# A change to a kernel

A Trainium2 kernel in raw Bass for eight cores. Each change is traced through the code before it is run; then its result is given, and at the end why.

## The inputs

The reference program's inputs, by name, type and shape, before any split over the cores:

~~~text
L0_attn_x: float32 [4, 4096, 1024]
L0_attn_wq: float32 [1024, 1024]
L0_attn_wk: float32 [256, 1024]
L0_attn_wv: float32 [256, 1024]
L0_attn_wo: float32 [1024, 1024]
L0_attn_q_norm_w: float32 [64]
L0_attn_k_norm_w: float32 [64]
L0_ffn_W_r: float32 [1024, 1024]
L0_ffn_W_k: float32 [1024, 1024]
L0_ffn_W_v: float32 [1024, 1024]
L0_ffn_mu_r: float32 [1024]
L0_ffn_mu_k: float32 [1024]
~~~

## The kernel

This version passes the check below. Parts that the changes do not touch are left out, as marked.

~~~python
import numpy as np
import concourse.bass as bass
import concourse.mybir as mybir
from concourse.bass_utils import run_bass_kernel_spmd
F32 = mybir.dt.float32
AF = mybir.ActivationFunctionType
ALU = mybir.AluOpType
AX = mybir.AxisListType
D = 1024
NCH = 8
NH = 16
B, L = 4, 4096
CORE_T = 2048
HALO = 16
TILE = 512
NT = CORE_T // TILE
KW = TILE + HALO
VW = TILE + 32
QB = 32
KB = 48
NPAIR = TILE // (2 * QB)
NEG = -1e30
NB = 11
SEG = 7
SLOTS = NB * SEG
NRING = 10
J_KV, J_Q, J_K, J_R, J_V, J_O = 0, 1, 3, 5, 7, 9
FIRST = {"xn": 0, "xk": 21, "xr": 35, "ka": 49, "o": 63}
TIDX = {"xn": 0, "xk": 1, "xr": 2, "ka": 3, "o": 4}
SEG_RAW = {0: 0, 2: 1, 5: 3}
SEG_S = {1: 2, 3: 3, 4: 1, 6: 4}
S_SEG = {1: 4, 2: 1, 3: 3, 4: 6}
def _mask(first):
    sl = np.array([2.0 ** (-0.5 * (h + 1)) for h in range(NH)], dtype=np.float64)
    m = np.full((4, QB, 2, 2, 2, KB), NEG, dtype=np.float64)
    for g in range(4):
        for par in range(2):
            for b in range(2):
                for i in range(QB):
                    for sub in range(2):
                        for j in range(i, i + 17):
                            if first and sub == 0 and j < 16:
                                continue
                            m[g, i, par, b, sub, j] = sl[4 * g + 2 * b + par] * (j - i - 16)
    return m.astype(np.float32).reshape(128, 8 * KB)
def _consts():
    c = {}
    c["ident"] = np.eye(128, dtype=np.float32)
    sel = np.zeros((128, 3 * 32), dtype=np.float32)
    selT = np.zeros((128, 3 * 128), dtype=np.float32)
    blk = np.zeros((128, 128), dtype=np.float32)
    for p in range(128):
        par = p // 64
        for a in range(3):
            sel[p, 32 * a + 2 * a + par] = 1.0 / 64.0
            for g in range(4):
                selT[32 * g + 2 * a + par, 128 * a + p] = 1.0 if a == 2 else 0.125
        blk[p, 64 * par: 64 * par + 64] = 1.0 / 64.0
    c["sel"], c["selT"], c["blk"] = sel, selT, blk
    return c
def build_program():
    nc = bass.Bass("TRN2", target_bir_lowering=False)
    inp = lambda name, shape: nc.dram_tensor(name, shape, F32, kind="ExternalInput").ap()
    xin = inp("xin", [D, HALO + CORE_T])
    yout = nc.dram_tensor("yout", [D, CORE_T], F32, kind="ExternalOutput").ap()
    w_raw = inp("w_raw", [NB * 4 * 128, 1024])
    w_sum = nc.dram_tensor("w_sum", [NB * 4 * 128, 1024], F32, kind="Internal").ap()
    c_ident = inp("c_ident", [128, 128])
    c_mask0 = inp("c_mask0", [128, 8 * KB])
    c_mask = inp("c_mask", [128, 8 * KB])
    c_sel = inp("c_sel", [128, 96])
    c_selT = inp("c_selT", [128, 384])
    c_blk = inp("c_blk", [128, 128])
    c_qnw = inp("c_qnw", [128, 1])
    c_knw = inp("c_knw", [128, 1])
    c_mur = inp("c_mur", [128, NCH])
    c_muk = inp("c_muk", [128, NCH])
    c_scal = inp("c_scal", [128, 2])
    sb = lambda name, shape: nc.alloc_sbuf_tensor(name, shape, F32).ap()
    pm = lambda name, shape: nc.alloc_psum_tensor(name, shape, F32).ap()
    xbuf = sb("xbuf", [128, NCH * TILE])
    xnbuf = sb("xnbuf", [128, NCH * (TILE + 1)])
    xrbuf = sb("xrbuf", [128, NCH * TILE])
    xkbuf = sb("xkbuf", [128, NCH * TILE])
# ... lines 85 to 97 left out
    pbuf = [sb("p0", [128, 512]), sb("p1", [128, 512])]
    ptbuf = sb("ptbuf", [128, 512])
    nmx = sb("nmx", [128, 8])
    psum_l = sb("psum_l", [128, 16])
    ident = sb("ident", [128, 128])
    sel = sb("sel", [128, 96])
    selT = sb("selT", [128, 384])
    blk = sb("blk", [128, 128])
    onesd = sb("onesd", [128, 128])
    qnw = sb("qnw", [128, 1])
    knw = sb("knw", [128, 1])
    mur = sb("mur", [128, NCH])
    muk = sb("muk", [128, NCH])
    scal = sb("scal", [128, 2])
    xhbuf = sb("xhbuf", [128, NCH * HALO])
    xhsq = sb("xhsq", [128, NCH * HALO])
    htmp = sb("htmp", [128, HALO])
    khsq = sb("khsq", [128, 2 * HALO])
    psA = pm("psA", [128, 512])
    psB = pm("psB", [128, 512])
    psC = pm("psC", [128, 512])
    psX = pm("psX", [128, 1024])
    psY = pm("psY", [128, 512])
    psZ = pm("psZ", [128, 1024])
    EPS_LN = scal[:, 0:1]
    EPS_RM = scal[:, 1:2]
    chunks = lambda b, w: b.rearrange("p (c t) -> p c t", t=w)
    X3 = chunks(xbuf, TILE)
    XNB = chunks(xnbuf, TILE + 1)
    XN = XNB[:, :, 1:TILE + 1]
    XP = XNB[:, :, 0:TILE]
    KA = XN
    XR3 = chunks(xrbuf, TILE)
    XK3 = chunks(xkbuf, TILE)
    Q3 = chunks(qbuf, TILE)
    R3 = chunks(rbuf, TILE)
# ... lines 134 to 138 left out
    XH3 = chunks(xhbuf, HALO)
    XHSQ3 = chunks(xhsq, HALO)
    KHSQ3 = chunks(khsq, HALO)
    xin3 = xin.rearrange("(c p) t -> p c t", p=128)
    yout3 = yout.rearrange("(c p) t -> p c t", p=128)
    SRC = {"xn": XN, "xk": XK3, "xr": XR3, "ka": KA, "o": Q3}
    BCAST = [psX[:, 0:512], psX[:, 512:1024], psY[:, 0:512], psZ[:, 512:1024]]
    stat = pbuf[0][:, 0:512]
    rows = pbuf[0][:, 0:512]
    def source(j):
        return "xn" if j < J_K else "xk" if j < J_R else "xr" if j < J_V else "ka" if j < J_O else "o"
    def out_view(j, m, n):
        if j == J_KV:
            return (K3, VT3)[m][:, :, HALO + 256 * n: HALO + 256 * n + 256]
        buf = Q3 if j < J_K else KA if j < J_R else R3
        c = 4 * m + 2 * ((j - 1) % 2)
        return buf[:, c:c + 2, 256 * n: 256 * n + 256]
# ... lines 156 to 161 left out
    def c11_scalar(t, j):
        return 7 * t + min(j + 1, 7)
    sem = lambda name: nc.semaphore(name).__enter__()
    with nc.Block() as block:
        d_const, d_mask, d_xh, d_y = sem("d_const"), sem("d_mask"), sem("d_xh"), sem("d_y")
        d_x0 = [sem("d_x0_%d" % i) for i in range(4)]
        d_x, d_xres = [sem("d_x0"), sem("d_x1")], [sem("d_xres0"), sem("d_xres1")]
        d_aux = sem("d_aux")
        d_w = [sem("d_w%d" % i) for i in range(NRING)]
        d_st = [sem("d_st%d" % i) for i in range(NRING)]
        t_seg, t_stat, t_halo, t_kvh, t_khms = sem("t_seg"), sem("t_stat"), sem("t_halo"), sem("t_kvh"), sem("t_khms")
        t_vtr, t_krms, t_qrms, t_rb = sem("t_vtr"), sem("t_krms"), sem("t_qrms"), sem("t_rb")
        t_qk, t_tr, t_pv = sem("t_qk"), sem("t_tr"), sem("t_pv")
        v_init, v_sum, v_fold, v_var, v_rstd, v_xm, v_xn = (sem("v_init"), sem("v_sum"), sem("v_fold"), sem("v_var"),
                                                           sem("v_rstd"), sem("v_xm"), sem("v_xn"))
        v_hvar, v_xh, v_kh = sem("v_hvar"), sem("v_xh"), sem("v_kh")
        v_xk, v_xr = sem("v_xk"), sem("v_xr")
        v_t = [sem("v_t%d" % (i + 1)) for i in range(4)]
        v_u2, v_c22a, v_c22, v_c21, v_c12, v_c11 = (sem("v_u2"), sem("v_c22a"), sem("v_c22"), sem("v_c21"),
                                                    sem("v_c12"), sem("v_c11"))
        v_hcopy, v_rrows, v_app = sem("v_hcopy"), sem("v_rrows"), sem("v_app")
# ... lines 183 to 187 left out
        s_v, s_ksq, s_qsq, s_rrows = sem("s_v"), sem("s_ksq"), sem("s_qsq"), sem("s_rrows")
        s_exp, s_pt, s_o = sem("s_exp"), sem("s_pt"), sem("s_o")
        g_stage, g_x = sem("g_stage"), sem("g_x")
        def sync_program(SY):
            for i in range(4):
                SY.dma_start(out=X3[:, 2 * i:2 * i + 2, :],
                             in_=xin3[:, 2 * i:2 * i + 2, HALO:HALO + TILE]).then_inc(d_x0[i], 16)
            def load(o):
                t, j, s = o // SLOTS, (o % SLOTS) // SEG, o % SEG
                if is_sum0(o):
                    return
                p = o - NRING
                if p >= 0:
                    SY.wait_ge(t_seg, p + 1)
                    if p < SLOTS:
                        if p % SEG == 0:
                            SY.wait_ge(v_sum, 4 * (p // SEG) + 3)
                        elif p % SEG in (1, 2):
                            SY.wait_ge(v_sum, 4 * (p // SEG) + 4)
                        if is_sum0(p):
                            SY.wait_ge(d_st[p % NRING], st_count(p))
                if s in SEG_RAW:
                    src = raw_dram(j, SEG_RAW[s])
                else:
                    src = sum_dram(j, SEG_S[s])
                    first = SEG * j + s
                    SY.wait_ge(d_st[first % NRING], st_count(first))
                SY.dma_start(out=opnd(o), in_=src).then_inc(d_w[o % NRING], 16)
            def load_aux(j):
                if j > 0:
                    SY.wait_ge(v_sum, 4 * (j - 1) + 3)
                    SY.wait_ge(t_kvh, 2)
                SY.dma_start(out=aux[:, :], in_=raw_dram(j, 2)).then_inc(d_aux, 16)
            def store_sum(j, i):
                o = SEG * j + S_SEG[i]
                SY.wait_ge(v_sum, 4 * j + i)
                SY.dma_start(out=sum_dram(j, i), in_=opnd(o)).then_inc(d_st[o % NRING], 16)
            def store_y(t, j):
                c = 2 * (j - J_O)
                SY.wait_ge(g_stage, 3 * (4 * t + j - J_V + 1))
                for m in range(2):
                    SY.dma_start(out=yout3[:, 4 * m + c:4 * m + c + 2, TILE * t:TILE * (t + 1)],
                                 in_=R3[:, 4 * m + c:4 * m + c + 2, :]).then_inc(d_y, 16)
            load(0)
            load(2)
            load_aux(0)
            load(5)
            SY.dma_start(out=mask0[:, :], in_=c_mask0[:, :]).then_inc(d_mask, 16)
            SY.dma_start(out=mask[:, :], in_=c_mask[:, :]).then_inc(d_mask, 16)
            load(7)
            for t in range(NT):
                for k in range(SLOTS):
# ... lines 240 to 250 left out
                            if b + 1 < NB:
                                load_aux(b + 1)
                        if s == 2:
                            store_sum(b, 4)
                    if 9 + g < SLOTS * NT and 9 + g != 7:
                        load(9 + g)
                    if k == 2 and t > 0:
                        store_y(t - 1, J_O + 1)
                    if k == 4 and t + 1 < NT:
                        SY.wait_ge(v_xn, 2 * t + 3)
                        for half in range(2):
                            SY.dma_start(out=X3[:, 4 * half:4 * half + 4, :],
                                         in_=xin3[:, 4 * half:4 * half + 4,
                                                  HALO + TILE * (t + 1):HALO + TILE * (t + 2)]).then_inc(d_x[half], 16)
                    if k == 49:
                        SY.wait_ge(t_seg, SLOTS * t + 49)
                        for c in (0, 4, 2, 6):
                            SY.dma_start(out=XR3[:, c:c + 2, :],
# ... lines 269 to 272 left out
            store_y(NT - 1, J_O + 1)
            SY.wait_ge(d_y, 16 * 4 * NT)
        def tensor_program(T):
            def ln_stat(t):
                T.wait_ge(v_fold, 2 * t + 1)
                T.matmul(psX[:, 0:512], onesd[:, :], XK3[:, 4, :], start=True, stop=True)
                T.wait_ge(v_fold, 2 * t + 2)
                T.matmul(psX[:, 512:1024], onesd[:, :], XK3[:, 0, :], start=True, stop=True).then_inc(t_stat, 1)
            def segment(t, k):
                j, s = k // SEG, k % SEG
# ... lines 283 to 290 left out
                if s == 0:
                    bank, mov = A3, src[:, 0:4, 0:256]
                    if name == "xn" and j == J_KV:
                        T.wait_ge(v_xn, 2 * t + 3 if t else 1)
                    elif j == J_K:
                        T.wait_ge(v_xk, 8 * t + 8)
# ... lines 297 to 300 left out
                    elif j == J_O:
                        T.wait_ge(s_o, NPAIR * t + NPAIR)
                    if bi > 0:
                        if 1 <= j <= J_V:
# ... lines 305 to 337 left out
                mm.then_inc(t_seg, 1)
            def qk(t, p):
                if p == 0:
                    T.wait_ge(v_app, 10 * t + 10)
                else:
                    T.wait_ge(v_sub, NPAIR * t + p)
                for sub in range(2):
                    qo = 2 * QB * p + QB * sub
                    for b in range(2):
                        for g in range(4):
                            for par in range(2):
                                col = 512 * par + 128 * b + 64 * sub
                                mm = T.matmul(psX[32 * g:32 * g + 32, col:col + KB],
                                              Q3[64 * par:64 * par + 64, 2 * g + b, qo:qo + QB],
                                              K3[64 * par:64 * par + 64, b, qo:qo + KB], start=True, stop=True,
                                              tile_position=(64 * par, 32 * g))
                mm.then_inc(t_qk, 1)
            def transposes(t, p):
                T.wait_ge(v_norm, NPAIR * t + p + 1)
                T.wait_ge(s_pt, NPAIR * t + p)
                for kv in range(4):
                    tr = T.transpose(psY[:, 128 * kv:128 * kv + 128], pbuf[p % 2][:, 128 * kv:128 * kv + 128],
                                     ident[:, :])
                tr.then_inc(t_tr, 1)
            def pv(t, p):
                T.wait_ge(s_pt, NPAIR * t + p + 1)
                T.wait_ge(s_o, NPAIR * t + p)
                for b in range(2):
                    for sub in range(2):
                        for par in range(2):
                            out = psZ[64 * par:64 * par + 64, 512 * sub:512 * sub + 256].rearrange(
                                "p (g b q) -> p g b q", g=4, b=2)[:, :, b, :]
                            vc = 256 * p + 128 * b + 64 * par
                            mm = T.matmul(out, vbuf[64 * sub:64 * sub + KB, vc:vc + 64],
                                          ptbuf[64 * sub:64 * sub + KB, 256 * par + 128 * b:256 * par + 128 * b + 128],
                                          start=True, stop=True, tile_position=(64 * sub, 64 * par))
                mm.then_inc(t_pv, 1)
            def rms_rows(ci, a, group, first, last):
                return T.matmul(psZ[32 * group:32 * group + 32, 0:512], sel[:, 32 * a:32 * a + 32], R3[:, ci, :],
                                start=first, stop=last, tile_position=(0, 32 * group), skip_group_check=True)
            def rms_bcast(group, a, out):
                return T.matmul(out, selT[32 * group:32 * group + 32, 128 * a:128 * a + 128],
                                rows[32 * group:32 * group + 32, :], start=True, stop=True,
                                tile_position=(32 * group, 0))
            def kv_halo(m):
                for co in range(2):
                    for ci in range(NCH):
                        w = (opnd(0) if ci < 4 else opnd(2)) if m == 0 else (aux if ci < 4 else opnd(5))
                        cc = 256 * (ci % 4) + 128 * co
                        mm = T.matmul(psZ[:, HALO * (2 * m + co):HALO * (2 * m + co) + HALO], w[:, cc:cc + 128],
                                      XH3[:, ci, :], start=(ci == 0), stop=(ci == NCH - 1))
                mm.then_inc(t_kvh, 1)
# ... lines 390 to 396 left out
            mm.then_inc(t_halo, 1)
            ln_stat(0)
            T.wait_ge(v_xh, 1)
            T.wait_ge(d_w[0], w_count(0))
            T.wait_ge(d_w[2], w_count(2))
            kv_halo(0)
            T.wait_ge(d_const, 16 * 9)
            for t in range(NT):
                for k in range(SLOTS):
                    if t == 0 and k == 1:
                        T.wait_ge(d_aux, 16)
                        T.wait_ge(d_w[5], w_count(5))
                        kv_halo(1)
                    if t == 0 and k == 2:
                        T.wait_ge(s_khsq, 1)
                        T.matmul(psZ[:, 64:96], blk[:, :], khsq[:, :], start=True, stop=True).then_inc(t_khms, 1)
                    if k == 9:
                        T.wait_ge(v_c21, NB * t + 1)
# ... lines 415 to 420 left out
                        for p in range(NPAIR):
                            for b in range(2):
                                col = 256 * (p % 4) + 128 * b
                                for sub in range(2):
                                    ko = 2 * QB * p + QB * sub
                                    tr = T.matmul((psX, psZ)[p // 4][64 * sub:64 * sub + 64, col:col + 128],
                                                  VT3[:, b, ko:ko + 64], ident[:, :], start=True, stop=True,
                                                  tile_position=(0, 64 * sub))
                        tr.then_inc(t_vtr, 1)
                    if k == 11:
                        T.wait_ge(s_v, t + 1)
                        T.wait_ge(s_ksq, t + 1)
                        rms_rows(6, 2, 0, True, False)
                        rms_rows(7, 2, 1, True, False).then_inc(t_krms, 1)
                    if k == 17:
                        T.wait_ge(s_qsq, 4 * t + 2)
                        for group, ci in enumerate((0, 1, 4, 5)):
                            rms_rows(ci, 0, group, group >= 2, False)
                    if k == 23:
                        T.wait_ge(s_qsq, 4 * t + 4)
                        for group, ci in enumerate((2, 3, 6, 7)):
                            mm = rms_rows(ci, 1, group, False, True)
                        mm.then_inc(t_qrms, 1)
                    if k == 25:
                        T.wait_ge(v_rrows, t + 1)
                        T.wait_ge(s_v, t + 1)
                        rms_bcast(0, 2, psX[:, 0:512])
                        rms_bcast(1, 2, psX[:, 512:1024])
                        rms_bcast(2, 0, psY[:, 0:512])
                        rms_bcast(3, 0, psZ[:, 512:1024]).then_inc(t_rb, 1)
                    if k == 26:
                        T.wait_ge(v_app, 10 * t + 4)
                        rms_bcast(0, 0, psX[:, 0:512])
                        rms_bcast(1, 0, psX[:, 512:1024])
                        rms_bcast(2, 1, psY[:, 0:512])
                        rms_bcast(3, 1, psZ[:, 512:1024]).then_inc(t_rb, 1)
                    if k == 27:
                        T.wait_ge(v_app, 10 * t + 8)
                        rms_bcast(0, 1, psX[:, 0:512])
                        rms_bcast(1, 1, psX[:, 512:1024]).then_inc(t_rb, 1)
                    if 29 <= k <= 50 and (k - 29) % 3 == 0:
                        qk(t, (k - 29) // 3)
                    if 32 <= k <= 53 and (k - 32) % 3 == 0:
                        transposes(t, (k - 32) // 3)
                    if 33 <= k <= 54 and (k - 33) % 3 == 0:
                        pv(t, (k - 33) // 3)
                    if k == 55 and t + 1 < NT:
                        T.wait_ge(v_sub, NPAIR * (t + 1))
                        ln_stat(t + 1)
                    segment(t, k)
        def vector_program(V):
            def make_sum(j, i):
# ... lines 473 to 493 left out
            def ln_fold(t, part):
                XKV = xkbuf.rearrange("p (s c t) -> p s c t", s=2, t=TILE)
                if part == 0:
                    V.wait_ge(s_sq, 2 * t + 4)
                    V.tensor_tensor(XK3[:, 0:4, :], XK3[:, 0:4, :], XK3[:, 4:8, :], op=ALU.add)
                elif part == 1:
                    V.tensor_tensor(XK3[:, 4:8, :], X3[:, 0:4, :], X3[:, 4:8, :], op=ALU.add)
                elif part == 2:
                    V.tensor_tensor(XKV[:, :, 0:2, :], XKV[:, :, 0:2, :], XKV[:, :, 2:4, :], op=ALU.add)
                else:
                    V.tensor_tensor(XKV[:, :, 0, :], XKV[:, :, 0, :], XKV[:, :, 1, :], op=ALU.add).then_inc(v_fold, 2)
            def ln_var(t):
                V.wait_ge(s_m2, t + 1)
                V.tensor_tensor(stat, psX[:, 512:1024], stat, op=ALU.subtract).then_inc(v_var, 1)
            def ln_rstd(t):
                V.wait_ge(s_std, t + 1)
                V.reciprocal(stat, stat)
            def ln_center(t, half):
                x = X3[:, 4 * half:4 * half + 4, :]
                V.wait_ge(s_m2, t + 1)
                V.tensor_tensor(x, x, psX[:, 0:512].unsqueeze(1).broadcast_to([128, 4, 512]),
                                op=ALU.subtract).then_inc(v_xm, 1)
            def ln_scale(t, half):
                V.tensor_tensor(XN[:, 4 * half:4 * half + 4, :], X3[:, 4 * half:4 * half + 4, :],
                                stat.unsqueeze(1).broadcast_to([128, 4, 512]), op=ALU.mult).then_inc(v_xn, 1)
            def shift_diff(half):
                c = slice(4 * half, 4 * half + 4)
                V.tensor_tensor(XR3[:, c, :], XN[:, c, :], XP[:, c, :], op=ALU.subtract)
            def mix(dst, mu, c, done):
                V.scalar_tensor_tensor(dst[:, c, :], XR3[:, c, :], mu[:, c:c + 1], XP[:, c, :],
                                       op0=ALU.mult, op1=ALU.add).then_inc(done, 1)
            def make_t(t, name, i):
                src = SRC[name]
# ... lines 527 to 573 left out
            def softmax_a(t, p):
                P3 = pbuf[p % 2].rearrange("p (s k) -> p s k", k=64)[:, :, 0:KB]
                P4 = pbuf[p % 2].rearrange("p (a s k) -> p a s k", a=2, k=64)[:, :, :, 0:KB]
                S4 = psX.rearrange("p (a s k) -> p a s k", a=2, k=64)[:, :, 0:4, 0:KB]
                m = mask0 if t == 0 and p == 0 else mask
                V.wait_ge(d_mask, 32)
                V.wait_ge(t_qk, NPAIR * t + p + 1)
                if NPAIR * t + p >= 2:
                    V.wait_ge(t_tr, NPAIR * t + p - 1)
                V.tensor_tensor(P4, S4, m.rearrange("p (a s k) -> p a s k", a=2, k=KB), op=ALU.add)
                V.drain()
                V.tensor_reduce(nmx[:, :], P3, axis=AX.X, op=ALU.max, negate=True)
                V.drain()
                V.tensor_tensor(P3, P3, nmx[:, :].unsqueeze(-1).broadcast_to([128, 8, KB]),
                                op=ALU.add).then_inc(v_sub, 1)
            def softmax_b(t, p):
                P3 = pbuf[p % 2].rearrange("p (s k) -> p s k", k=64)[:, :, 0:KB]
                V.wait_ge(s_exp, NPAIR * t + p + 1)
                V.tensor_reduce(psum_l[:, 0:8], P3, axis=AX.X, op=ALU.add)
                V.drain()
                V.reciprocal(psum_l[:, 8:16], psum_l[:, 0:8])
                V.drain()
                V.tensor_tensor(P3, P3, psum_l[:, 8:16].unsqueeze(-1).broadcast_to([128, 8, KB]),
                                op=ALU.mult).then_inc(v_norm, 1)
# ... lines 598 to 623 left out
            V.tensor_tensor(XH3, XH3, htmp[:, :].unsqueeze(1).broadcast_to([128, NCH, HALO]),
                            op=ALU.mult).then_inc(v_xh, 1)
            V.drain()
            V.tensor_copy(XNB[:, :, 0], XH3[:, :, HALO - 1])
# ... lines 628 to 632 left out
            V.tensor_tensor(XN[:, 0:4, 0:256], X3[:, 0:4, 0:256],
                            stat[:, 0:256].unsqueeze(1).broadcast_to([128, 4, 256]), op=ALU.mult).then_inc(v_xn, 1)
            V.reciprocal(stat[:, 256:512], stat[:, 256:512])
            V.drain()
            V.tensor_tensor(XN[:, 0:4, 256:512], X3[:, 0:4, 256:512],
                            stat[:, 256:512].unsqueeze(1).broadcast_to([128, 4, 256]), op=ALU.mult).then_inc(v_xn, 1)
            ln_center(0, 1)
            V.drain()
# ... lines 641 to 647 left out
            for t in range(NT):
                for k in range(SLOTS):
# ... lines 650 to 669 left out
                        make_t(t + 1, "xn", k - SLOTS + 2)
                    if k == 0:
                        if t > 0:
                            V.tensor_copy(K3[:, :, 0:HALO], K3[:, :, TILE:TILE + HALO])
                            V.tensor_copy(VT3[:, :, 0:HALO], VT3[:, :, TILE:TILE + HALO]).then_inc(v_hcopy, 1)
                    if t == 0 and k == 4:
                        V.wait_ge(d_const, 16 * 9)
                        V.wait_ge(s_khstd, 1)
                        V.reciprocal(khsq[:, :], khsq[:, :])
                        V.drain()
                        V.scalar_tensor_tensor(K3[:, :, 0:HALO], K3[:, :, 0:HALO], knw[:, 0:1], KHSQ3,
                                               op0=ALU.mult, op1=ALU.mult).then_inc(v_kh, 1)
                    if t == 0:
                        if k in (2, 3):
# ... lines 684 to 689 left out
                        mix(XR3, mur, k - 1, v_xr)
                    if k == 20:
                        V.tensor_copy(XNB[:, :, 0], XNB[:, :, TILE])
                    if k == 24:
                        V.wait_ge(s_rrows, t + 1)
                        V.reciprocal(rows, rows).then_inc(v_rrows, 1)
                    if k == 25:
                        V.wait_ge(t_rb, 3 * t + 1)
                        for c in range(2):
                            V.scalar_tensor_tensor(K3[:, c, HALO:KW], K3[:, c, HALO:KW], knw[:, 0:1],
                                                   psX[:, 512 * c:512 * c + 512], op0=ALU.mult,
                                                   op1=ALU.mult).then_inc(v_app, 1)
                        for c in range(2):
                            V.scalar_tensor_tensor(Q3[:, 4 + c, :], Q3[:, 4 + c, :], qnw[:, 0:1],
                                                   BCAST[2 + c], op0=ALU.mult,
                                                   op1=ALU.mult).then_inc(v_app, 1)
                    if k == 26:
                        V.wait_ge(t_rb, 3 * t + 2)
                        for c in range(4):
                            qc = (0, 1, 6, 7)[c]
                            V.scalar_tensor_tensor(Q3[:, qc, :], Q3[:, qc, :], qnw[:, 0:1], BCAST[c], op0=ALU.mult,
                                                   op1=ALU.mult).then_inc(v_app, 1)
                    if k == 27:
                        V.wait_ge(t_rb, 3 * t + 3)
                        for c in range(2):
                            V.scalar_tensor_tensor(Q3[:, 2 + c, :], Q3[:, 2 + c, :], qnw[:, 0:1],
                                                   psX[:, 512 * c:512 * c + 512], op0=ALU.mult,
                                                   op1=ALU.mult).then_inc(v_app, 1)
                    if 29 <= k <= 50 and (k - 29) % 3 == 0:
                        softmax_a(t, (k - 29) // 3)
                    if 30 <= k <= 51 and (k - 30) % 3 == 0:
                        softmax_b(t, (k - 30) // 3)
                    if t + 1 < NT:
                        if k in (40, 43, 46, 49):
                            ln_fold(t + 1, (40, 43, 46, 49).index(k))
                        if k == 56:
                            ln_var(t + 1)
                            ln_center(t + 1, 0)
# ... lines 728 to 742 left out
        def scalar_program(S):
# ... lines 744 to 775 left out
            def ln_square(t, half):
                c = slice(4 * half, 4 * half + 4)
                S.wait_ge(d_x[half], 16 * t)
                S.activation(XK3[:, c, :], X3[:, c, :], AF.Square).then_inc(s_sq, 1)
            def ln_m2(t):
                S.wait_ge(t_stat, t + 1)
                S.activation(stat, psX[:, 0:512], AF.Square).then_inc(s_m2, 1)
            def ln_std(t):
                S.wait_ge(v_var, t + 1)
                S.activation(stat, stat, AF.Sqrt, bias=EPS_LN).then_inc(s_std, 1)
            S.dma_start(out=XH3, in_=xin3[:, :, 0:HALO]).then_inc(d_xh, 16)
            for dst, src in [(scal, c_scal), (muk, c_muk), (mur, c_mur), (ident, c_ident), (sel, c_sel),
                             (selT, c_selT), (blk, c_blk), (qnw, c_qnw), (knw, c_knw)]:
                S.dma_start(out=dst[:, :], in_=src[:, :]).then_inc(d_const, 16)
            def square_quarter(i):
                S.wait_ge(d_x0[i], 16)
                S.activation(XK3[:, 2 * i:2 * i + 2, :], X3[:, 2 * i:2 * i + 2, :], AF.Square).then_inc(s_sq, 1)
            S.wait_ge(d_xh, 16)
            S.activation(XHSQ3, XH3, AF.Square).then_inc(s_hsq, 1)
            for i in range(3):
                square_quarter(i)
            S.wait_ge(t_halo, 1)
            S.activation(htmp[:, :], psY[:, 0:HALO], AF.Square).then_inc(s_hm2, 1)
            square_quarter(3)
            S.wait_ge(v_hvar, 1)
            S.wait_ge(d_const, 16 * 9)
            S.activation(htmp[:, :], htmp[:, :], AF.Sqrt, bias=EPS_LN).then_inc(s_hstd, 1)
            ln_m2(0)
            ln_std(0)
            for t in range(NT):
                for k in range(SLOTS):
                    if k > 0:
                        evacuate(t, k - 1)
                    if t == 0 and k == 1:
                        S.wait_ge(t_kvh, 2)
                        S.copy(K3[:, :, 0:HALO], psZ[:, 0:32].rearrange("p (c t) -> p c t", t=HALO)).then_inc(s_kvh, 1)
                        S.copy(VT3[:, :, 0:HALO],
                               psZ[:, 32:64].rearrange("p (c t) -> p c t", t=HALO)).then_inc(s_kvh, 1)
                        S.drain()
                        S.activation(KHSQ3, K3[:, :, 0:HALO], AF.Square).then_inc(s_khsq, 1)
                    if t == 0 and k == 2:
                        S.wait_ge(t_khms, 1)
                        S.activation(khsq[:, :], psZ[:, 64:96], AF.Sqrt, bias=EPS_RM).then_inc(s_khstd, 1)
                    if k == 9:
                        S.wait_ge(v_c12, NB * t + 1)
                        S.wait_ge(d_y, 16 * 4 * t)
                        S.drain()
                        S.activation(R3[:, 6:8, :], K3[:, :, HALO:KW], AF.Square).then_inc(s_ksq, 1)
                        S.wait_ge(t_vtr, t + 1)
                        S.copy(vbuf[:, 0:1024], psX[:, :])
                        S.copy(vbuf[:, 1024:2048], psZ[:, :]).then_inc(s_v, 1)
                    if k in (15, 21):
                        S.drain()
                    if k == 15:
                        S.wait_ge(v_c12, NB * t + 2)
                        S.activation(R3[:, 0:2, :], Q3[:, 0:2, :], AF.Square).then_inc(s_qsq, 1)
                        S.activation(R3[:, 4:6, :], Q3[:, 4:6, :], AF.Square).then_inc(s_qsq, 1)
                    if k == 21:
                        S.wait_ge(t_krms, t + 1)
                        S.wait_ge(v_c21, NB * t + 3)
                        S.activation(R3[:, 6:8, :], Q3[:, 6:8, :], AF.Square).then_inc(s_qsq, 1)
                        S.wait_ge(v_c12, NB * t + 3)
                        S.activation(R3[:, 2:4, :], Q3[:, 2:4, :], AF.Square).then_inc(s_qsq, 1)
                    if k == 23:
                        S.wait_ge(t_qrms, t + 1)
                        S.activation(rows, psZ[:, 0:512], AF.Sqrt, bias=EPS_RM).then_inc(s_rrows, 1)
                    if 32 <= k <= 53 and (k - 32) % 3 == 0:
                        p = (k - 32) // 3
                        S.wait_ge(t_tr, NPAIR * t + p + 1)
                        S.wait_ge(t_pv, NPAIR * t + p)
                        S.copy(ptbuf[:, :], psY[:, :]).then_inc(s_pt, 1)
                    if 29 <= k <= 50 and (k - 29) % 3 == 0:
                        p = (k - 29) // 3
                        P3 = pbuf[p % 2].rearrange("p (s k) -> p s k", k=64)[:, :, 0:KB]
                        S.wait_ge(v_sub, NPAIR * t + p + 1)
                        S.activation(P3, P3, AF.Exp).then_inc(s_exp, 1)
                    if 33 <= k <= 54 and (k - 33) % 3 == 0:
                        p = (k - 33) // 3
                        S.wait_ge(t_pv, NPAIR * t + p + 1)
                        S.copy(Q3[:, :, 2 * QB * p:2 * QB * p + 2 * QB].rearrange("p c (s q) -> p c s q", s=2),
                               psZ.rearrange("p (s c q) -> p c s q", s=2, q=QB)[:, 0:8, :, :]).then_inc(s_o, 1)
                    if t + 1 < NT:
                        if k in (37, 38):
                            if k == 37:
# ... lines 860 to 865 left out
        def gpsimd_program(G):
            for t in range(NT):
                for j in range(J_V, NB):
                    bi = NB * t + j
                    sub = (j - 1) % 2
                    if j < J_O:
# ... lines 872 to 876 left out
                        for done, m, n, st in ((v_c22, 1, 1, C22V), (v_c21, 1, 0, S1V), (v_c12, 0, 1, U2V)):
                            dst = out_view(j, m, n)
                            c = 4 * m + 2 * sub
                            G.wait_ge(done, bi + 1)
                            G.tensor_tensor(dst, dst, st, op=ALU.mult).then_inc(g_stage, 1)
                            G.drain()
                            G.tensor_tensor(dst, dst, XR3[:, c:c + 2, 256 * n:256 * n + 256],
# ... lines 884 to 895 left out
_NC_CACHE = [None]
def _operands(wt, cols):
    out = []
    for m in range(2):
        for kh in range(2):
            w = wt[512 * kh:512 * kh + 512, cols[m]:cols[m] + 256]
            out.append(w.reshape(4, 128, 256).transpose(1, 0, 2).reshape(128, 1024))
    return out
def kernel(L0_attn_x, L0_attn_wq, L0_attn_wk, L0_attn_wv, L0_attn_wo,
# ... lines 905 to 913 left out
            ops += _operands(wt, (256 * sub, 512 + 256 * sub))
    w_raw = f32c(np.concatenate(ops, axis=0))
    qnw = f32c(np.tile(np.asarray(L0_attn_q_norm_w), 2)[:, None])
    knw = f32c(np.tile(np.asarray(L0_attn_k_norm_w), 2)[:, None])
    mur = f32c(np.asarray(L0_ffn_mu_r).reshape(NCH, 128).T)
    muk = f32c(np.asarray(L0_ffn_mu_k).reshape(NCH, 128).T)
    scal = f32c(np.tile(np.array([1e-5, 0.01], dtype=np.float32), (128, 1)))
    cn = _consts()
    mask0, mask = _mask(True), _mask(False)
    in_maps = []
    for c in range(8):
        b, h = c // 2, c % 2
        xt = x[b].T
        if h == 0:
            xcore = np.concatenate(
                [np.zeros((D, HALO), dtype=np.float32), xt[:, :CORE_T]], axis=1)
        else:
            xcore = xt[:, CORE_T - HALO: 2 * CORE_T]
        in_maps.append({
            "xin": np.ascontiguousarray(xcore), "w_raw": w_raw,
            "c_ident": cn["ident"], "c_mask0": mask0 if h == 0 else mask, "c_mask": mask,
            "c_sel": cn["sel"], "c_selT": cn["selT"], "c_blk": cn["blk"],
            "c_qnw": qnw, "c_knw": knw, "c_mur": mur, "c_muk": muk, "c_scal": scal,
        })
    if _NC_CACHE[0] is None:
        _NC_CACHE[0] = build_program()
    nc = _NC_CACHE[0]
    res = run_bass_kernel_spmd(nc, in_maps, core_ids=list(range(8)))
# ... lines 942 to 947 left out
~~~

## The check

Each version is built for the chip and then run in the instruction-level simulator with its race detector on. The run must end, and the outputs must be finite and agree with the reference within bounds. A version can fail by a data race, a semaphore race, a deadlock, NaN or inf, wrong values, a read of memory that it has not written, or a refusal by the build. The simulator fills memory that was never written with NaN and refuses most reads of bytes that still belong to an earlier tile.

## Change 1, to the kernel above

~~~diff
--- before.py
+++ after.py
@@ -47,16 +47,13 @@
     c = {}
     c["ident"] = np.eye(128, dtype=np.float32)
     sel = np.zeros((128, 3 * 32), dtype=np.float32)
-    selT = np.zeros((128, 3 * 128), dtype=np.float32)
     blk = np.zeros((128, 128), dtype=np.float32)
     for p in range(128):
         par = p // 64
         for a in range(3):
-            sel[p, 32 * a + 2 * a + par] = 1.0 / 64.0
-            for g in range(4):
-                selT[32 * g + 2 * a + par, 128 * a + p] = 1.0 if a == 2 else 0.125
+            sel[p, 32 * a + 2 * a + par] = 1.0 / 64.0 if a == 2 else 1.0
         blk[p, 64 * par: 64 * par + 64] = 1.0 / 64.0
-    c["sel"], c["selT"], c["blk"] = sel, selT, blk
+    c["sel"], c["blk"] = sel, blk
     return c
 def build_program():
     nc = bass.Bass("TRN2", target_bir_lowering=False)
@@ -65,17 +62,17 @@
     yout = nc.dram_tensor("yout", [D, CORE_T], F32, kind="ExternalOutput").ap()
     w_raw = inp("w_raw", [NB * 4 * 128, 1024])
     w_sum = nc.dram_tensor("w_sum", [NB * 4 * 128, 1024], F32, kind="Internal").ap()
+    rr_dram = nc.dram_tensor("rr", [4, 32, TILE], F32, kind="Internal").ap()
     c_ident = inp("c_ident", [128, 128])
     c_mask0 = inp("c_mask0", [128, 8 * KB])
     c_mask = inp("c_mask", [128, 8 * KB])
     c_sel = inp("c_sel", [128, 96])
-    c_selT = inp("c_selT", [128, 384])
     c_blk = inp("c_blk", [128, 128])
     c_qnw = inp("c_qnw", [128, 1])
     c_knw = inp("c_knw", [128, 1])
     c_mur = inp("c_mur", [128, NCH])
     c_muk = inp("c_muk", [128, NCH])
-    c_scal = inp("c_scal", [128, 2])
+    c_scal = inp("c_scal", [128, 3])
     sb = lambda name, shape: nc.alloc_sbuf_tensor(name, shape, F32).ap()
     pm = lambda name, shape: nc.alloc_psum_tensor(name, shape, F32).ap()
     xbuf = sb("xbuf", [128, NCH * TILE])
@@ -101,14 +98,13 @@
     psum_l = sb("psum_l", [128, 16])
     ident = sb("ident", [128, 128])
     sel = sb("sel", [128, 96])
-    selT = sb("selT", [128, 384])
     blk = sb("blk", [128, 128])
     onesd = sb("onesd", [128, 128])
     qnw = sb("qnw", [128, 1])
     knw = sb("knw", [128, 1])
     mur = sb("mur", [128, NCH])
     muk = sb("muk", [128, NCH])
-    scal = sb("scal", [128, 2])
+    scal = sb("scal", [128, 3])
     xhbuf = sb("xhbuf", [128, NCH * HALO])
     xhsq = sb("xhsq", [128, NCH * HALO])
     htmp = sb("htmp", [128, HALO])
@@ -121,6 +117,7 @@
     psZ = pm("psZ", [128, 1024])
     EPS_LN = scal[:, 0:1]
     EPS_RM = scal[:, 1:2]
+    EPS_ROWS = scal[:, 2:3]
     chunks = lambda b, w: b.rearrange("p (c t) -> p c t", t=w)
     X3 = chunks(xbuf, TILE)
     XNB = chunks(xnbuf, TILE + 1)
@@ -142,7 +139,7 @@
     xin3 = xin.rearrange("(c p) t -> p c t", p=128)
     yout3 = yout.rearrange("(c p) t -> p c t", p=128)
     SRC = {"xn": XN, "xk": XK3, "xr": XR3, "ka": KA, "o": Q3}
-    BCAST = [psX[:, 0:512], psX[:, 512:1024], psY[:, 0:512], psZ[:, 512:1024]]
+    KNORM = [ptbuf, pbuf[1]]
     stat = pbuf[0][:, 0:512]
     rows = pbuf[0][:, 0:512]
     def source(j):
@@ -170,7 +167,9 @@
         d_w = [sem("d_w%d" % i) for i in range(NRING)]
         d_st = [sem("d_st%d" % i) for i in range(NRING)]
         t_seg, t_stat, t_halo, t_kvh, t_khms = sem("t_seg"), sem("t_stat"), sem("t_halo"), sem("t_kvh"), sem("t_khms")
-        t_vtr, t_krms, t_qrms, t_rb = sem("t_vtr"), sem("t_krms"), sem("t_qrms"), sem("t_rb")
+        t_vtr, t_krms, t_qrms = sem("t_vtr"), sem("t_krms"), sem("t_qrms")
+        d_rr, d_kn = sem("d_rr"), sem("d_kn")
+        d_qn = [sem("d_qn0"), sem("d_qn1")]
         t_qk, t_tr, t_pv = sem("t_qk"), sem("t_tr"), sem("t_pv")
         v_init, v_sum, v_fold, v_var, v_rstd, v_xm, v_xn = (sem("v_init"), sem("v_sum"), sem("v_fold"), sem("v_var"),
                                                            sem("v_rstd"), sem("v_xm"), sem("v_xn"))
@@ -222,6 +221,23 @@
                 o = SEG * j + S_SEG[i]
                 SY.wait_ge(v_sum, 4 * j + i)
                 SY.dma_start(out=sum_dram(j, i), in_=opnd(o)).then_inc(d_st[o % NRING], 16)
+            def store_norms(t):
+                SY.wait_ge(v_rrows, t + 1)
+                SY.dma_start(out=rr_dram.rearrange("g r t -> (g r) t"), in_=rows).then_inc(d_rr, 16)
+            def load_norms(t):
+                SY.wait_ge(d_rr, 16 * (t + 1))
+                if t > 0:
+                    SY.wait_ge(t_pv, NPAIR * t)
+                for c in range(2):
+                    for par in range(2):
+                        SY.dma_start(out=KNORM[c][64 * par:64 * par + 64, :],
+                                     in_=rr_dram[c, 4 + par, :].unsqueeze(0).broadcast_to([64, TILE])
+                                     ).then_inc(d_kn, 16)
+                for a in range(2):
+                    for par in range(2):
+                        SY.dma_start(out=R3[64 * par:64 * par + 64, 4 * a:4 * a + 4, :],
+                                     in_=rr_dram[:, 2 * a + par, :].unsqueeze(0).broadcast_to([64, 4, TILE])
+                                     ).then_inc(d_qn[a], 16)
             def store_y(t, j):
                 c = 2 * (j - J_O)
                 SY.wait_ge(g_stage, 3 * (4 * t + j - J_V + 1))
@@ -254,6 +270,9 @@
                             store_sum(b, 4)
                     if 9 + g < SLOTS * NT and 9 + g != 7:
                         load(9 + g)
+                    if k == 25:
+                        store_norms(t)
+                        load_norms(t)
                     if k == 2 and t > 0:
                         store_y(t - 1, J_O + 1)
                     if k == 4 and t + 1 < NT:
@@ -375,10 +394,6 @@
             def rms_rows(ci, a, group, first, last):
                 return T.matmul(psZ[32 * group:32 * group + 32, 0:512], sel[:, 32 * a:32 * a + 32], R3[:, ci, :],
                                 start=first, stop=last, tile_position=(0, 32 * group), skip_group_check=True)
-            def rms_bcast(group, a, out):
-                return T.matmul(out, selT[32 * group:32 * group + 32, 128 * a:128 * a + 128],
-                                rows[32 * group:32 * group + 32, :], start=True, stop=True,
-                                tile_position=(32 * group, 0))
             def kv_halo(m):
                 for co in range(2):
                     for ci in range(NCH):
@@ -400,7 +415,7 @@
             T.wait_ge(d_w[0], w_count(0))
             T.wait_ge(d_w[2], w_count(2))
             kv_halo(0)
-            T.wait_ge(d_const, 16 * 9)
+            T.wait_ge(d_const, 16 * 8)
             for t in range(NT):
                 for k in range(SLOTS):
                     if t == 0 and k == 1:
@@ -441,29 +456,12 @@
                         for group, ci in enumerate((2, 3, 6, 7)):
                             mm = rms_rows(ci, 1, group, False, True)
                         mm.then_inc(t_qrms, 1)
-                    if k == 25:
-                        T.wait_ge(v_rrows, t + 1)
-                        T.wait_ge(s_v, t + 1)
-                        rms_bcast(0, 2, psX[:, 0:512])
-                        rms_bcast(1, 2, psX[:, 512:1024])
-                        rms_bcast(2, 0, psY[:, 0:512])
-                        rms_bcast(3, 0, psZ[:, 512:1024]).then_inc(t_rb, 1)
-                    if k == 26:
-                        T.wait_ge(v_app, 10 * t + 4)
-                        rms_bcast(0, 0, psX[:, 0:512])
-                        rms_bcast(1, 0, psX[:, 512:1024])
-                        rms_bcast(2, 1, psY[:, 0:512])
-                        rms_bcast(3, 1, psZ[:, 512:1024]).then_inc(t_rb, 1)
-                    if k == 27:
-                        T.wait_ge(v_app, 10 * t + 8)
-                        rms_bcast(0, 1, psX[:, 0:512])
-                        rms_bcast(1, 1, psX[:, 512:1024]).then_inc(t_rb, 1)
-                    if 29 <= k <= 50 and (k - 29) % 3 == 0:
-                        qk(t, (k - 29) // 3)
-                    if 32 <= k <= 53 and (k - 32) % 3 == 0:
-                        transposes(t, (k - 32) // 3)
+                    if 30 <= k <= 51 and (k - 30) % 3 == 0:
+                        qk(t, (k - 30) // 3)
                     if 33 <= k <= 54 and (k - 33) % 3 == 0:
-                        pv(t, (k - 33) // 3)
+                        transposes(t, (k - 33) // 3)
+                    if 34 <= k <= 55 and (k - 34) % 3 == 0:
+                        pv(t, (k - 34) // 3)
                     if k == 55 and t + 1 < NT:
                         T.wait_ge(v_sub, NPAIR * (t + 1))
                         ln_stat(t + 1)
@@ -673,7 +671,7 @@
                             V.tensor_copy(K3[:, :, 0:HALO], K3[:, :, TILE:TILE + HALO])
                             V.tensor_copy(VT3[:, :, 0:HALO], VT3[:, :, TILE:TILE + HALO]).then_inc(v_hcopy, 1)
                     if t == 0 and k == 4:
-                        V.wait_ge(d_const, 16 * 9)
+                        V.wait_ge(d_const, 16 * 8)
                         V.wait_ge(s_khstd, 1)
                         V.reciprocal(khsq[:, :], khsq[:, :])
                         V.drain()
@@ -693,32 +691,21 @@
                     if k == 24:
                         V.wait_ge(s_rrows, t + 1)
                         V.reciprocal(rows, rows).then_inc(v_rrows, 1)
-                    if k == 25:
-                        V.wait_ge(t_rb, 3 * t + 1)
+                    if k == 26:
+                        V.wait_ge(d_kn, 64 * (t + 1))
                         for c in range(2):
                             V.scalar_tensor_tensor(K3[:, c, HALO:KW], K3[:, c, HALO:KW], knw[:, 0:1],
-                                                   psX[:, 512 * c:512 * c + 512], op0=ALU.mult,
-                                                   op1=ALU.mult).then_inc(v_app, 1)
-                        for c in range(2):
-                            V.scalar_tensor_tensor(Q3[:, 4 + c, :], Q3[:, 4 + c, :], qnw[:, 0:1],
-                                                   BCAST[2 + c], op0=ALU.mult,
-                                                   op1=ALU.mult).then_inc(v_app, 1)
-                    if k == 26:
-                        V.wait_ge(t_rb, 3 * t + 2)
-                        for c in range(4):
-                            qc = (0, 1, 6, 7)[c]
-                            V.scalar_tensor_tensor(Q3[:, qc, :], Q3[:, qc, :], qnw[:, 0:1], BCAST[c], op0=ALU.mult,
-                                                   op1=ALU.mult).then_inc(v_app, 1)
-                    if k == 27:
-                        V.wait_ge(t_rb, 3 * t + 3)
-                        for c in range(2):
-                            V.scalar_tensor_tensor(Q3[:, 2 + c, :], Q3[:, 2 + c, :], qnw[:, 0:1],
-                                                   psX[:, 512 * c:512 * c + 512], op0=ALU.mult,
-                                                   op1=ALU.mult).then_inc(v_app, 1)
-                    if 29 <= k <= 50 and (k - 29) % 3 == 0:
-                        softmax_a(t, (k - 29) // 3)
+                                                   KNORM[c][:, :], op0=ALU.mult, op1=ALU.mult).then_inc(v_app, 1)
+                    if k in (27, 28):
+                        a = k - 27
+                        V.wait_ge(d_qn[a], 32 * (t + 1))
+                        for g, c in enumerate(((0, 1, 4, 5), (2, 3, 6, 7))[a]):
+                            V.scalar_tensor_tensor(Q3[:, c, :], Q3[:, c, :], qnw[:, 0:1], R3[:, 4 * a + g, :],
+                                                   op0=ALU.mult, op1=ALU.mult).then_inc(v_app, 1)
                     if 30 <= k <= 51 and (k - 30) % 3 == 0:
-                        softmax_b(t, (k - 30) // 3)
+                        softmax_a(t, (k - 30) // 3)
+                    if 31 <= k <= 52 and (k - 31) % 3 == 0:
+                        softmax_b(t, (k - 31) // 3)
                     if t + 1 < NT:
                         if k in (40, 43, 46, 49):
                             ln_fold(t + 1, (40, 43, 46, 49).index(k))
@@ -785,7 +772,7 @@
                 S.activation(stat, stat, AF.Sqrt, bias=EPS_LN).then_inc(s_std, 1)
             S.dma_start(out=XH3, in_=xin3[:, :, 0:HALO]).then_inc(d_xh, 16)
             for dst, src in [(scal, c_scal), (muk, c_muk), (mur, c_mur), (ident, c_ident), (sel, c_sel),
-                             (selT, c_selT), (blk, c_blk), (qnw, c_qnw), (knw, c_knw)]:
+                             (blk, c_blk), (qnw, c_qnw), (knw, c_knw)]:
                 S.dma_start(out=dst[:, :], in_=src[:, :]).then_inc(d_const, 16)
             def square_quarter(i):
                 S.wait_ge(d_x0[i], 16)
@@ -798,7 +785,7 @@
             S.activation(htmp[:, :], psY[:, 0:HALO], AF.Square).then_inc(s_hm2, 1)
             square_quarter(3)
             S.wait_ge(v_hvar, 1)
-            S.wait_ge(d_const, 16 * 9)
+            S.wait_ge(d_const, 16 * 8)
             S.activation(htmp[:, :], htmp[:, :], AF.Sqrt, bias=EPS_LN).then_inc(s_hstd, 1)
             ln_m2(0)
             ln_std(0)
@@ -838,19 +825,19 @@
                         S.activation(R3[:, 2:4, :], Q3[:, 2:4, :], AF.Square).then_inc(s_qsq, 1)
                     if k == 23:
                         S.wait_ge(t_qrms, t + 1)
-                        S.activation(rows, psZ[:, 0:512], AF.Sqrt, bias=EPS_RM).then_inc(s_rrows, 1)
-                    if 32 <= k <= 53 and (k - 32) % 3 == 0:
-                        p = (k - 32) // 3
+                        S.activation(rows, psZ[:, 0:512], AF.Sqrt, bias=EPS_ROWS).then_inc(s_rrows, 1)
+                    if 33 <= k <= 54 and (k - 33) % 3 == 0:
+                        p = (k - 33) // 3
                         S.wait_ge(t_tr, NPAIR * t + p + 1)
                         S.wait_ge(t_pv, NPAIR * t + p)
                         S.copy(ptbuf[:, :], psY[:, :]).then_inc(s_pt, 1)
-                    if 29 <= k <= 50 and (k - 29) % 3 == 0:
-                        p = (k - 29) // 3
+                    if 30 <= k <= 51 and (k - 30) % 3 == 0:
+                        p = (k - 30) // 3
                         P3 = pbuf[p % 2].rearrange("p (s k) -> p s k", k=64)[:, :, 0:KB]
                         S.wait_ge(v_sub, NPAIR * t + p + 1)
                         S.activation(P3, P3, AF.Exp).then_inc(s_exp, 1)
-                    if 33 <= k <= 54 and (k - 33) % 3 == 0:
-                        p = (k - 33) // 3
+                    if 34 <= k <= 55 and (k - 34) % 3 == 0:
+                        p = (k - 34) // 3
                         S.wait_ge(t_pv, NPAIR * t + p + 1)
                         S.copy(Q3[:, :, 2 * QB * p:2 * QB * p + 2 * QB].rearrange("p c (s q) -> p c s q", s=2),
                                psZ.rearrange("p (s c q) -> p c s q", s=2, q=QB)[:, 0:8, :, :]).then_inc(s_o, 1)
@@ -917,7 +904,9 @@
     knw = f32c(np.tile(np.asarray(L0_attn_k_norm_w), 2)[:, None])
     mur = f32c(np.asarray(L0_ffn_mu_r).reshape(NCH, 128).T)
     muk = f32c(np.asarray(L0_ffn_mu_k).reshape(NCH, 128).T)
-    scal = f32c(np.tile(np.array([1e-5, 0.01], dtype=np.float32), (128, 1)))
+    scal = f32c(np.tile(np.array([1e-5, 0.01, 0.64], dtype=np.float32), (128, 1)))
+    for g in range(4):
+        scal[32 * g + 4:32 * g + 6, 2] = 0.01
     cn = _consts()
     mask0, mask = _mask(True), _mask(False)
     in_maps = []
@@ -932,7 +921,7 @@
         in_maps.append({
             "xin": np.ascontiguousarray(xcore), "w_raw": w_raw,
             "c_ident": cn["ident"], "c_mask0": mask0 if h == 0 else mask, "c_mask": mask,
-            "c_sel": cn["sel"], "c_selT": cn["selT"], "c_blk": cn["blk"],
+            "c_sel": cn["sel"], "c_blk": cn["blk"],
             "c_qnw": qnw, "c_knw": knw, "c_mur": mur, "c_muk": muk, "c_scal": scal,
         })
     if _NC_CACHE[0] is None:
~~~

### Trace

1. The diff in order.
 - `_consts`: drops `selT`; `sel` becomes 1.0 for a = 0, 1 and stays 1/64 for a = 2.
 - Declarations: adds DRAM `rr` [4, 32, 512]; `scal` grows to 3 columns; `EPS_ROWS`; `KNORM = [ptbuf, pbuf[1]]` replaces `BCAST`.
 - Semaphores: `t_rb` goes; `d_rr`, `d_kn`, `d_qn[2]` come.
 - Sync: `store_norms` and `load_norms` at k = 25, writing ptbuf, pbuf[1] and R3.
 - Tensor: broadcast matmuls into psX, psY, psZ go; `qk`, `transposes`, `pv` move one slot later.
 - Vector: norms applied at k = 26, 27, 28; softmax moves one slot.
 - Scalar: eps for `rows`; exp, ptbuf copy and output copy move one slot.
 - `d_const` waits: 9 become 8. Host: the third `scal` column.

2. Constants. The load list is now scal, muk, mur, ident, sel, blk, qnw, knw: eight DMAs, 128 increments. The three changed waits ask for 16 * 8 = 128, which the list meets exactly.

3. Arithmetic. For Q the matmul now gives 64·ms; with 0.64 the square root is 8·sqrt(ms + 0.01), and the reciprocal is 0.125/sqrt(ms + 0.01), the old value with selT's 0.125. For K the rows are 2a + par = 4, 5; `scal[32 * g + 4:32 * g + 6, 2] = 0.01` with sel 1/64 gives the old value times 1.0. Unused rows hold 0 + 0.64, so no inf. khsq still uses `EPS_RM`.

4. Are the rows mapped to the right chunks? At k = 17 groups 0..3 take chunks (0, 1, 4, 5) with a = 0; at k = 23 (2, 3, 6, 7) with a = 1; at k = 11 K squares in R3 6, 7 go to groups 0, 1 with a = 2. The load puts `rr_dram[g, 2 * a + par]` into R3 chunk 4a + g, partitions 64·par up. Vector at k = 27 pairs chunk (0, 1, 4, 5)[g] with R3 g, and at k = 28 (2, 3, 6, 7)[g] with R3 4 + g. K chunk c uses `rr_dram[c, 4 + par]`. All agree. Source shapes [1, 512] to [64, 512] and [1, 4, 512] to [64, 4, 512] match their destinations; only sources repeat, which the Trainium skill's DMA page permits. Dim 0 of each SBUF side is the partition.

5. DRAM round trip. `store_norms` waits `v_rrows` t + 1, incremented by the reciprocal that produces rows. `load_norms` waits `d_rr` 16(t + 1), the full count of the only store so far. The DMA page says an earlier DMA's data is safe only after its completion semaphore; this wait supplies that. Could tile t + 1's store overwrite rr while tile t's loads read it? That store follows v_rrows t + 2, after Vector waited for d_kn 64(t + 1) and both d_qn 32(t + 1). Closed.

6. Semaphore counts. d_kn gets four DMAs of 16: 64, 128, 192, 256 at the four tiles, and each wait takes all of them. Each d_qn gets two, 32 per tile. No next-tile increment can arrive early, by the chain in step 5. No partial count is waited for.

7. R3 as target. Readers before: rms_rows at k = 11, 17, 23. t_qrms comes on the last matmul; matmuls complete in program order by the TensorE page. Then s_rrows, v_rrows, d_rr: every square has been read. The previous tile's output stores from R3 are covered by Scalar's `S.wait_ge(d_y, 16 * 4 * t)` at k = 9, ahead of the new squares. The next use of R3 is evacuation of j = 5, segment 35 on. Tensor passes `T.wait_ge(v_app, 10 * t + 10)` at k = 30 first, so these evacuations, gated on that output, come after all R3 multiplies. v_app counts 2 + 4 + 4 = 10; still right.

8. ptbuf and pbuf[1]. For t = 1, `t_pv` 8 means the last pv of tile 0 has read ptbuf; pbuf[1]'s last transpose (p = 7) precedes that pv on Tensor. For t = 0 neither has been used by attention. Vector reads both at k = 26; the first ptbuf copy follows t_tr, which follows v_norm, so it is later. pbuf[1] is next written by softmax_a p = 1 on the same engine, behind the `V.drain()` calls of softmax_a p = 0. Padding columns 48..63 of each 64 now hold finite norms; pv reads only KB = 48 partitions per half, so they never enter a result. An initial memset of pbuf[1], if any, lies in left-out Vector lines.

9. rows shares pbuf[0]. softmax_a p = 0 writes it at k = 30, after Vector's own d_kn wait, which implies the store finished. Closed.

10. Removed Tensor waits. `s_v` was also awaited at k = 11, so vtr data in psX and psZ has been copied out. psX is next written by qk after v_app. psZ bank 0 was last read by Scalar for rows; pv follows s_rrows through v_rrows, d_rr, d_kn and v_app. psY is first written by transposes at k = 33, after v_norm. No bank overlap appears.

11. Can Sync's block at k = 25 deadlock? Before blocking it has, in tile 0, issued load(33), whose p = 23 needs t_seg 24. v_rrows comes from Vector k = 24, needing Scalar and Tensor k = 23 only. In tile 0 the loads reach segment 33, and what the block waits for needs Tensor only up to k = 23, so no operand needed for it lies behind the block. Vector halts at k = 26 for d_kn. Would Sync at k ≤ 25 wait for a sum that Vector makes after k = 26? The printed load waits reach v_sum 16 (p = 23, block 3). The store and aux waits depend on b in left-out lines; `store_sum(b, 4)` at s = 2 cannot be placed from the print. In later tiles t_pv 8t is already past when v_rrows t + 1 is reached.

12. Moved pipeline. qk p waits v_sub 8t + p from Vector k = 30 + 3(p − 1). transposes p at 33 + 3p wait v_norm from Vector 31 + 3p, with exp at Scalar 30 + 3p. pv at 34 + 3p waits the ptbuf copy at Scalar 33 + 3p. Last trip p = 7: qk 51, transpose 54, pv 55, output copy 55. At Tensor k = 55 pv precedes `ln_stat`, which waits v_sub 8(t + 1), produced at Vector k = 51. Overwriting stat follows t_stat, hence the p = 6 transpose of pbuf[0]. Segment 63 waits s_o 8t + 8, done at k = 55. Offsets inside the chain are unchanged.

13. Operands. scalar_tensor_tensor reads K3 or Q3 and KNORM or R3, all SBUF starting at partition 0, one quadrant, so the VectorE hang condition does not arise.

14. Weighing. No printed line gives a fault. The riskiest new access is the DMA overwrite of R3, closed by the t_qrms, s_rrows, v_rrows, d_rr chain before and v_app 10t + 10 after. What remains is Sync's left-out sum stores against the k = 25 block. The forecast is a pass.

Verdict before the run: it passes the check (chance of passing: 77 in 100).

### Result

The version passed the check. It also gave the right result on a Trainium2 chip.

## Why change 1 passed

A near version failed with a semaphore race:

~~~text
SemaphoreRace: DVE (I-6307) waits for semaphore $143 d_qn >= 32, which can be met by SP (I-142) (incremented it to 16), SP (I-143) (incremented it to 32) and also by SP (I-144) (incremented it to 48), SP (I-145) (incremented it to 64): on hardware the wait may pass after either.
~~~

From that version to this one:

~~~diff
--- before.py
+++ after.py
@@ -169,5 +169,6 @@
         t_seg, t_stat, t_halo, t_kvh, t_khms = sem("t_seg"), sem("t_stat"), sem("t_halo"), sem("t_kvh"), sem("t_khms")
         t_vtr, t_krms, t_qrms = sem("t_vtr"), sem("t_krms"), sem("t_qrms")
-        d_rr, d_kn, d_qn = sem("d_rr"), sem("d_kn"), sem("d_qn")
+        d_rr, d_kn = sem("d_rr"), sem("d_kn")
+        d_qn = [sem("d_qn0"), sem("d_qn1")]
         t_qk, t_tr, t_pv = sem("t_qk"), sem("t_tr"), sem("t_pv")
         v_init, v_sum, v_fold, v_var, v_rstd, v_xm, v_xn = (sem("v_init"), sem("v_sum"), sem("v_fold"), sem("v_var"),
@@ -237,5 +238,5 @@
                         SY.dma_start(out=R3[64 * par:64 * par + 64, 4 * a:4 * a + 4, :],
                                      in_=rr_dram[:, 2 * a + par, :].unsqueeze(0).broadcast_to([64, 4, TILE])
-                                     ).then_inc(d_qn, 16)
+                                     ).then_inc(d_qn[a], 16)
             def store_y(t, j):
                 c = 2 * (j - J_O)
@@ -698,5 +699,5 @@
                     if k in (27, 28):
                         a = k - 27
-                        V.wait_ge(d_qn, 64 * t + 32 * a + 32)
+                        V.wait_ge(d_qn[a], 32 * (t + 1))
                         for g, c in enumerate(((0, 1, 4, 5), (2, 3, 6, 7))[a]):
                             V.scalar_tensor_tensor(Q3[:, c, :], Q3[:, c, :], qnw[:, 0:1], R3[:, 4 * a + g, :],
~~~

The place that could most easily have broken is the count on the norm loads for Q. `load_norms` issues four DMAs into R3, two for a = 0 and two for a = 1, with no wait between them, and Vector starts on the a = 0 half before the a = 1 half is awaited.

This version gives each half its own semaphore: `.then_inc(d_qn[a], 16)` and `V.wait_ge(d_qn[a], 32 * (t + 1))`. Each wait then takes every increment issued so far on its semaphore, 2 × 16 per tile, so no other DMA can supply part of it. The next tile's loads cannot run ahead: they follow `d_rr`, which follows `v_rrows` t + 2, and Vector reaches that after both waits.

The near version used one `d_qn` and waited for `64 * t + 32 * a + 32`. Its message says that 32 can be met by I-142 and I-143 and also by I-144 and I-145; the counts 16 to 64 and the order of the code make these the a = 0 and the a = 1 loads of tile 0. The Trainium skill's DMA page states the rule: engines finish independently, so a later DMA's increments can fill an earlier one's count. `d_kn` shares one semaphore among four DMAs safely, because its only wait takes all 64.

The trace in hindsight. The forecast was right. Step 6 decided it: "No partial count is waited for" is the property that the near version lacked, though the step does not spell out that splitting `d_qn` supplies it. Two steps are loose. Step 3 says that unused rows hold 0 + 0.64; rows 4 and 5 of groups 2 and 3 are unused too and hold 0 + 0.01, which is still above zero. Step 5 calls the store of rr "the only store so far", which holds for tile 0 alone; in later tiles `16 * (t + 1)` takes all t + 1 stores, so the wait is still full. Steps 8 and 11 touch left-out lines: the initial state of `pbuf[1]` and the place of `store_sum(b, 4)`. The pass settles step 11's doubt in the simulator, and the right result on the chip shows that the run also ended there. Step 7 also leans on the unseen `evacuate` for the next write of R3, which it calls "gated on that output".

To carry over. When several DMAs in flight share a semaphore, check that every wait asks for the sum of all increments except those ordered after the wait or after the increments that it counts; a wait for the first few, with the rest ordered after neither, needs its own semaphore, as `d_qn[a]` has here.
